# A change to a kernel

A Trainium2 kernel in Tile. Each change is traced through the code before it is run; then its result is given, and at the end why.

## The inputs

From the reference program:

~~~python
kernel_name = 'mk_seq_postln_d1_jaxref_r4_360aa1'
_drawn_inputs = setup_inputs
def setup_inputs(seed: int=0):
    np.random.seed(seed)
    _w = jnp.asarray
    def _L0_attn_setup():
        import math
        import jax, jax.numpy as jnp
        import numpy as np
        EPS_SUM = 1e-07
        EPS_NORM = 1e-12
        def _l2norm(x, axis):
            n = jnp.sqrt(jnp.sum(x * x, axis=axis, keepdims=True))
            return x / jnp.maximum(n, EPS_NORM)
        key = jax.random.key(seed)
        ks = jax.random.split(key, 5)
        b, N, C = (4, 1024, 256)
        x = jax.random.normal(ks[0], (b, N, C), dtype=jnp.float32)
        Wqkv = jax.random.normal(ks[1], (C, 3 * C), dtype=jnp.float32) / math.sqrt(C)
        bqkv = jax.random.normal(ks[2], (3 * C,), dtype=jnp.float32) * 0.01
        Wln = jax.random.normal(ks[3], (C, C), dtype=jnp.float32) / math.sqrt(C)
        bln = jax.random.normal(ks[4], (C,), dtype=jnp.float32) * 0.01
        return {'x': x, 'Wqkv': Wqkv, 'bqkv': bqkv, 'Wln': Wln, 'bln': bln}
    _L0_attn_in = _L0_attn_setup()
    def _L0_ffn_setup():
        import jax, jax.numpy as jnp
        import numpy as np
        B, S, D = (4, 1024, 256)
        E, H = (16, 128)
        key = jax.random.key(seed)
        k0, k1, k2, k3 = jax.random.split(key, 4)
        std = 1.0 / np.sqrt(D)
        input_tensor = jax.random.normal(k0, (B, S, D), dtype=jnp.float32)
        expert_sel = jax.random.normal(k1, (E, D), dtype=jnp.float32) * std
        keys = jax.random.normal(k2, (E, D, H), dtype=jnp.float32) * std
        values = jax.random.normal(k3, (E, H, D), dtype=jnp.float32) * (1.0 / np.sqrt(E * H))
        return {'input_tensor': input_tensor, 'expert_sel': expert_sel, 'keys': keys, 'values': values}
    _L0_ffn_in = _L0_ffn_setup()
    _d = {'L0_attn_x': _L0_attn_in['x'], 'L0_attn_Wqkv': _L0_attn_in['Wqkv'], 'L0_attn_bqkv': _L0_attn_in['bqkv'], 'L0_attn_Wln': _L0_attn_in['Wln'], 'L0_attn_bln': _L0_attn_in['bln'], 'L0_ffn_expert_sel': _L0_ffn_in['expert_sel'], 'L0_ffn_keys': _L0_ffn_in['keys'], 'L0_ffn_values': _L0_ffn_in['values']}
    _x0 = _d['L0_attn_x']
    _d['L0_attn_x'] = jax.random.normal(jax.random.fold_in(jax.random.key(seed), 1), (8, 1024, 256), dtype=_x0.dtype)
    del _x0
    return _d
def setup_inputs(seed=0):
    import zlib
    import numpy as np
    out = dict(_drawn_inputs(seed))
    spreads = {}
    factors = {'L0_attn_bln': 8.0}
    for name, (base, spread) in spreads.items():
        noise = np.random.default_rng([zlib.crc32(name.encode()), seed]).standard_normal(out[name].shape)
        drawn = base * np.exp(spread * noise) if base else spread * noise
        out[name] = jnp.asarray(drawn.astype(out[name].dtype))
    for name, factor in factors.items():
        out[name] = (out[name] * factor).astype(out[name].dtype)
    return out
~~~

## The kernel

This version passes the check below. Parts that the changes do not touch are left out, as marked.

~~~python
import heapq
import math
from contextlib import ExitStack
import concourse.bass as bass
import concourse.tile as tile
from concourse import mybir
from concourse._compat import with_exitstack
F32 = mybir.dt.float32
FR = mybir.dt.float32r
AF = mybir.ActivationFunctionType
ALU = mybir.AluOpType
AX = mybir.AxisListType
P = 128
D = 256
CH = 512
NE = 16
# ... lines 17 to 20 left out
LAG = 2
SOON = 3
EARLY = 14
WARM = 14
# ... lines 25 to 41 stand in the diff
        return 0.3 * count
    return count * ((n + (190 if plain else 340)) / 1200 + (0.19 if accum else 0))
def c_dve(n, count=1, fast=False, ptr=False):
    if n <= 8:
        return 0.165 * count
    return count * ((n / (2 if fast else 1) + 150) / 960 + (0.05 if ptr else 0))
# ... lines 48 to 51 left out
        self.tag, self.shape, self.dtype, self.name = tag, shape, dtype, name
        self.accesses, self.left, self.slot, self.ap = [], 0, None, None
# ... lines 54 to 64 left out
class Work:
# ... lines 66 to 72 left out
    def add(self, eng, cost, key, fn, r=(), w=(), port=False, after=()):
        t = Task()
        if len(eng) == 1:
            cost, fn, port = {eng: cost}, {eng: fn}, {eng: port}
        t.eng, t.cost, t.key, t.fn, t.port = eng, cost, key, fn, port
        t.id, t.deps, t.outs, t.bufs, t.news = len(self.tasks), set(after), [], {}, []
        for many, writes in ((r, False), (w, True)):
            for x in many:
                b, part = x if isinstance(x, tuple) else (x, None)
                for other, opart, owrites in b.accesses:
                    if (writes or owrites) and meet(part, opart) and other is not t:
                        t.deps.add(other)
                b.accesses.append((t, part, writes))
                t.bufs[b] = None
        for d in t.deps:
            d.outs.append(t)
        self.tasks.append(t)
        return t
    def pack(self, part, before, rank, release):
        free, port = {e: 0.0 for e in "TVSGD"}, {"V": 0.0, "G": 0.0}
        left = {t: len(before[t]) for t in part}
        after = {t: [] for t in part}
# ... lines 95 to 136 left out
        part = [t for t in self.tasks if t.tail is not None]
# ... lines 138 to 143 left out
        for _ in range(rounds):
# ... lines 145 to 152 left out
    def order(self):
        free = {e: 0.0 for e in "TVSGD"}
        port = {"V": 0.0, "G": 0.0}
        slot_free = {tag: [0.0] * n for tag, n in self.slots.items()}
# ... lines 157 to 162 left out
        for t in reversed(self.tasks):
            after = [o.tail for o in t.outs if o.tail is not None]
# ... lines 165 to 168 left out
        ready = {e: [] for e in free}
# ... lines 170 to 174 left out
        done_ids, at, dma, lanes = set(), 0, 0.0, []
        events, now, left = [0.0], 0.0, len(self.tasks)
        issued, first = [], sum(t.tail is not None for t in self.tasks)
        while left:
# ... lines 179 to 181 left out
            now = heapq.heappop(events)
# ... lines 183 to 185 left out
            while moved:
# ... lines 187 to 191 left out
                for e in free:
# ... lines 193 to 195 left out
                    for entry in ready[e]:
                        key, _, t, when = entry
                        if when > now + 1e-9 or key > limit or (best and (key, t.id) > best[:2]):
                            continue
                        if t.port[e] and port["G" if e == "V" else "V"] > now + 1e-9:
                            continue
                        if any(max(now, free[o]) + t.cost[o] < now + t.cost[e] + (0.6 if o == "S" else -0.05) for o in t.eng if o != e and e != "S"):
                            continue
                        if e == "G" and first and t.tail is None and t.port[e]:
                            continue
                        need = {}
                        for b in t.bufs:
                            if b.slot is None:
                                need[b.tag] = need.get(b.tag, 0) + 1
                        if any(sum(x <= now + 1e-9 for x in slot_free[g]) < k + (first > 0 and t.tail is None and g == "att") for g, k in need.items()):
                            continue
                        best = (key, t.id, entry)
                    if best is None:
                        if e == "T" and self.idle and issued and first and now > 0.4:
                            fill = Task()
                            fill.eng, fill.fn, fill.news, fill.start, fill.done = e, {e: self.idle}, [], now, now + 0.44
                            fill.cost, fill.key, fill.bufs, fill.tail = {e: 0.44}, 0, {}, None
# ... lines 218 to 269 left out
def attn_ffn_kernel(ctx, tc, x, xT, wqT, wk, wvT, wlnT, bcols, brows, selT, keys, values, outT):
    nc = tc.nc
    NCHK = x.shape[0] // CH
    V, S, G, T = nc.vector, nc.scalar, nc.gpsimd, nc.tensor
    ENG = {"V": V, "G": G}
    const = ctx.enter_context(tc.tile_pool(name="const", bufs=1))
    sb = ctx.enter_context(tc.tile_pool(name="sb", bufs=1))
# ... lines 277 to 279 left out
    add = work.add
    def sbuf(tag, shape, name, dtype=F32):
        return work.buf(tag, shape, dtype, name)
    def psum(name, tag="att"):
        return work.buf(tag, [P, CH], F32, name)
    def tiny(name):
        return work.buf("tiny", [P, 4], F32, name)
# ... lines 287 to 294 left out
    def mm_group(out, terms, first=True, last=True):
# ... lines 296 to 301 left out
    def newton(key, v, y, a, scale, r, w, n=CH):
# ... lines 303 to 311 left out
    def high(key, h, b, n, r, w, free=True):
        if free:
            add("VS", {"V": c_dve(n, fast=True), "S": c_act(n, plain=True)}, key,
                {"V": lambda: V.tensor_copy(h(), b()), "S": lambda: S.copy(h(), b())}, r=r, w=w, port={"V": True, "S": False})
        else:
            add("S", c_act(n, plain=True), key, lambda: S.copy(h(), b()), r=r, w=w)
    def apply(key, out, a, b, op, n, r, w, engines="VG"):
        fns = {e: (lambda e=e: ENG[e].tensor_tensor(out(), a(), b(), op)) for e in engines}
        cost = {"V": c_dve(n), "G": c_pool(n)}
        if len(engines) == 1:
            add(engines, cost[engines], key, fns[engines], r=r, w=w, port=True)
        else:
            add(engines, cost, key, fns, r=r, w=w, port={"V": True, "G": True})
    def spare(key):
        return "VG" if key < EARLY else "G"
    def along(col, n, m, rows=P):
        return col.rearrange("p (t o) -> p t o", o=1).to_broadcast([rows, n, m])
    def cbuf(name, shape, dtype=F32):
        return work.buf("const", shape, dtype, name)
    c_zero, c_eps, c_20ln2 = cbuf("c_zero", [P, 1]), cbuf("c_eps", [P, 1]), cbuf("c_20ln2", [P, 1])
    ones, one_r, ident = cbuf("ones", [P, P]), cbuf("one_r", [P, P], FR), cbuf("ident", [P, P])
    wkh, wkl, wqh, wql, wvlh, wvll, wyh, wyl = (
        cbuf(n, [P, 2, D], FR) for n in ("wkh", "wkl", "wqh", "wql", "wvlh", "wvll", "wyh", "wyl")
# ... lines 335 to 339 left out
    keyh, keyl, valh, vall = {}, {}, {}, {}
    S.preload_act_table_set("natural_log_exp_and_others")
    add("V", 0.4, -900, lambda: (V.memset(c_zero.ap, 0.0), V.memset(c_eps.ap, EPS_SUM),
                                 V.memset(c_20ln2.ap, 20.0 * math.log(2.0))), w=[c_zero, c_eps, c_20ln2])
    add("G", 0.3, -900, lambda: G.memset(ones.ap, 1.0), w=[ones])
# ... lines 345 to 351 stand in the diff
    def keep_warm():
        for _ in range(2):
# ... lines 354 to 360 stand in the diff
    def wpart(i):
        return (wqT, wk)[i].rearrange("(k p) n -> p k n", p=P)
    def row_means(m, src):
        n = src.shape[1]
        V.tensor_reduce(m[:, :n], src, AX.X, ALU.add)
        V.tensor_scalar(m[:, :n], m[:, :n], -1.0 / D, None, ALU.mult)
    def mean_of(key, b, n=2):
# ... lines 368 to 378 left out
                "V": lambda k=k: V.tensor_scalar(h[:, k], b[:, k], m[:, k : k + 1], None, ALU.add),
                "S": lambda k=k: S.activation(h[:, k], b[:, k], AF.Identity, bias=m[:, k : k + 1]),
            }, r=[b, m], w=[(h, k)], port={"V": True, "S": False})
            add("V", c_dve(D, ptr=True), key, lambda k=k: V.scalar_tensor_tensor(
                l[:, k], b[:, k], m[:, k : k + 1], f(h[:, k]), ALU.add, ALU.subtract), r=[b, m, (h, k)], w=[(l, k)], port=True)
    def centered(name, src, key, tag):
        t = psum(name + "_c", tag)
        def run(k):
            mm_group(t[:, k * D : (k + 1) * D], [(src[:, m, k * P : (k + 1) * P], ic[:, m, :]) for m in range(2)])
        for k in range(2):
            add("T", c_mm(D, 2, full=True), key, lambda k=k: run(k), r=[src, ic], w=[(t, k)])
        return t
    def halves(b):
        return b.rearrange("p (k d) -> p k d", k=2)
# ... lines 393 to 433 stand in the diff
            tk = slice((2 * g + j) * P, (2 * g + j + 1) * P)
            terms = []
            for k in range(2):
                terms += passes3(xh[c][:, k, tk], xl[c][:, k, tk], wh[:, k, :], wl[:, k, :])
# ... lines 438 to 442 left out
    def squares(key, q, g, s, src=None):
        def run(t):
            S.activation(q[:, t, :], q[:, t, :] if src is None else src[:, t % 2 * D : (t % 2 + 1) * D], AF.Square,
                         bias=c_zero.ap, accum_out=s[:, t : t + 1])
# ... lines 447 to 451 left out
    def u_k(c, key):
        b = c // PER_B
        even = c % PER_B == 0
# ... lines 455 to 462 stand in the diff
            if c < 2:
                add("T", c_mm(D, 14), key + g, lambda g=g, t=t: project(c, g, t, wkh, wkl, 1),
                    r=x_parts(c, g) + [wkh, wkl, rows, bhl], w=[t])
# ... lines 466 to 468 left out
            add("V", c_dve(CH), key + g + 0.5, lambda t=t, tt=tt: V.tensor_tensor(
                q[:, tt, :], t.ap.rearrange("p (j d) -> p j d", j=2), bkbc.ap.to_broadcast([P, 2, D]), ALU.add),
                r=[t, bkbc], w=[(q, tt)])
# ... lines 472 to 497 left out
            add("V", c_dve(CH), key + 8, lambda: V.tensor_tensor(asb[b].ap, t.ap, asb[b].ap, ALU.add), r=[t, asb[b]], w=[asb[b]])
        def sums(i, src, at):
            s0, s1 = (lambda: src[:, 0:2, :]), (lambda: src[:, 2:4, :])
            t0, t1, to = (lambda: src[:, 0, :]), (lambda: src[:, 1, :]), (lambda: a[:, i, :])
# ... lines 502 to 505 left out
            else:
                apply(at, t0, t0, t1, ALU.add, D, [src], [src], engines)
                apply(at, to, to, t0, ALU.add, D, [src, (a, i)], [(a, i)], engines)
        for i, src in enumerate((q, kss)):
            sums(i, src, key + 6 + i)
# ... lines 511 to 517 stand in the diff
        add("S", c_act(CH, plain=True), key, lambda: S.copy(ah.ap, as2(asb[b].ap)), r=[asb[b]], w=[ah])
        add("V", c_dve(CH), key + 0.3, lambda: V.tensor_tensor(al.ap, as2(asb[b].ap), f(ah.ap), ALU.subtract),
            r=[asb[b], ah], w=[al], port=True)
        def mcs():
            for i in range(4):
                cols = slice(i % 2 * P, (i % 2 + 1) * P)
# ... lines 524 to 537 left out
        def mmm(ct):
            cols = slice(ct * P, (ct + 1) * P)
# ... lines 540 to 553 left out
        def mlo():
            for ct in range(2):
                V.scalar_tensor_tensor(ml[b][:, ct, :], mt[:, ct * D : (ct + 1) * D], ky[:, ct : ct + 1],
                                       f(mh[b][:, ct, :]), ALU.mult, ALU.subtract)
        add("V", c_dve(D, 2, ptr=True), key + 2.6, mlo, r=[mt, ky, mh[b]], w=[ml[b]], port=True)
    q2h, q2l = {}, {}
# ... lines 560 to 566 stand in the diff
            if c < 2:
                add("T", c_mm(D, 14), key + g, lambda g=g, t=t: project(c, g, t, wqh, wql, 0),
                    r=x_parts(c, g) + [wqh, wql, rows, bhl], w=[t])
                squares(key + g + 0.7, q, g, s, t)
                continue
            add("T", c_mm(D, 12), key + g, lambda g=g, t=t: project(c, g, t, wqh, wql), r=x_parts(c, g) + [wqh, wql], w=[t])
            add("V", c_dve(CH), key + g + 0.5, lambda t=t, tt=tt: V.tensor_tensor(
                q[:, tt, :], t.ap.rearrange("p (j d) -> p j d", j=2), bqbc.ap.to_broadcast([P, 2, D]), ALU.add),
                r=[t, bqbc], w=[(q, tt)])
# ... lines 576 to 586 left out
        add("V", 0.17, key + 4.5, lambda: V.tensor_scalar(n2.ap, n2.ap, 1e-24, None, ALU.max), r=[n2], w=[n2])
# ... lines 588 to 606 left out
            add("V", c_dve(CH), key + 7.5 + ct * 0.2, lambda ct=ct, o=o: V.tensor_tensor(
                q2l[c][:, ct, :], o.ap, f(q2h[c][:, ct, :]), ALU.subtract), r=[o, (q2h[c], ct)], w=[(q2l[c], ct)])
    def colsum(sq, key, name):
        hl, t, s = sbuf("t2", [P, CH], name + "hl", FR), psum(name), sbuf("t2", [P, CH], name + "s")
        first, second = (lambda: sq[:, 0, :]), (lambda: sq[:, 1, :])
# ... lines 612 to 620 left out
    ych, ycl, v1, selt, selb = {}, {}, {}, {}, {}
    soon = []
    def gates_first(sq, key):
        yh, yl = ych[0], ycl[0]
        zt, gt = psum("zt"), psum("gt")
# ... lines 626 to 638 left out
        add("V", 0.17, key + 0.1, lambda: V.tensor_scalar(v.ap, tt[:, 0:4], 1.0 / D, EPS_LN, ALU.mult, ALU.add), r=[tt], w=[v])
        add("S", 0.35, key + 0.1, lambda: S.copy(zs[:, 1], zv(32)), r=[zt], w=[(zs, 1)])
        add("V", 0.23, key + 0.2, lambda: V.tensor_tensor(zs[:, 0], zv(0), zs[:, 1], ALU.add), r=[zt, (zs, 1)], w=[(zs, 0)])
# ... lines 642 to 650 left out
        add("V", 0.2, key + 0.6, lambda: V.tensor_scalar(zs[:, 0], zs[:, 0], 2.0**62, 1.0, ALU.min, ALU.add), r=[(zs, 0)], w=[(zs, 0)])
# ... lines 652 to 655 left out
        def out():
            V.tensor_tensor(zs[:, 0], zs[:, 0], a[:, 0], ALU.mult)
            V.scalar_tensor_tensor(a[:, 1], zs[:, 0], 2.0, a[:, 0], ALU.subtract, ALU.mult, reverse0=True)
        add("V", 0.46, key + 0.8, out, r=[(zs, 0), a], w=[(zs, 0), a])
        def turn():
            for j in range(4):
                T.transpose(gt[:NE, j * P : (j + 1) * P], a[:, 1, j, :], ident.ap)
        add("T", 0.5, key + 0.9, turn, r=[a, ident], w=[gt])
        gs = sbuf("t2", [P, CH], "gs")
# ... lines 665 to 673 stand in the diff
        b = c // PER_B
        ych[c], ycl[c] = yh, yl = [sbuf(t, [P, 2, CH], f"{t}{c}", FR) for t in ("ych", "ycl")]
        sq = sbuf("t4", [P, 2, CH], f"ysq{c}")
        def ymx(t, jt):
            cols = slice(jt * P, (jt + 1) * P)
            terms = []
            for k in range(2):
                terms += passes3(wyh[:, k, cols], wyl[:, k, cols], xh[c][:, k, :], xl[c][:, k, :])
            mm_group(t.ap, terms, last=False)
        def ymq(t, jt):
            cols = slice(jt * P, (jt + 1) * P)
            terms = []
            for k in range(2):
# ... lines 687 to 695 stand in the diff
            add("S", c_act(CH), k0 + 0.8, lambda t=t, jt=jt: S.activation(sq[:, jt, :], t.ap, AF.Square, bias=by[:, jt : jt + 1]),
                r=[t, by], w=[(sq, jt)])
            add("V", c_dve(CH, ptr=True), k0 + 0.9, lambda t=t, jt=jt: V.scalar_tensor_tensor(
                yl[:, jt, :], t.ap, by[:, jt : jt + 1], f(yh[:, jt, :]), ALU.add, ALU.subtract), r=[t, by, (yh, jt)], w=[(yl, jt)])
# ... lines 700 to 703 left out
            add("V", c_dve(CH), key + 8, lambda: V.tensor_scalar(v.ap, tot.ap, 1.0 / D, EPS_LN, ALU.mult, ALU.add), r=[tot], w=[v])
# ... lines 705 to 717 left out
        add("V", c_dve(CH), key + 1, lambda: V.tensor_tensor(z(), z0[:NE, :], z(), ALU.add), r=[z0, (gr, 1)], w=[(gr, 1)])
        tot = colsum(sq, key, f"yv{c}")
        v1[c] = v = sbuf("v1", [P, CH], f"v1_{c}")
        add("V", c_dve(CH), key + 1.6, lambda: V.tensor_scalar(v.ap, tot.ap, 1.0 / D, EPS_LN, ALU.mult, ALU.add), r=[tot], w=[v])
# ... lines 722 to 725 left out
        add("V", c_dve(CH), key + 0.8, lambda: V.tensor_tensor(z(), z(), a(), ALU.mult), r=[gr], w=[(gr, 1)], port=True)
        add("S", c_act(CH), key + 1.2, lambda: S.activation(z(), z(), AF.Exp, bias=c_zero[:NE], scale=-1.0), r=[(gr, 1), c_zero], w=[(gr, 1)])
        add("V", c_dve(CH, fast=True), key + 1.6, lambda: V.tensor_scalar(z(), z(), 2.0**62, 1.0, ALU.min, ALU.add),
            r=[(gr, 1)], w=[(gr, 1)], port=True)
        add("S", c_act(CH), key + 2, lambda: S.activation(a(), z(), AF.Ln, bias=c_zero[:NE]), r=[(gr, 1), c_zero], w=[(gr, 0)])
        add("S", c_act(CH), key + 2.1, lambda: S.activation(a(), a(), AF.Exp, bias=c_zero[:NE], scale=-1.0), r=[(gr, 0), c_zero], w=[(gr, 0)])
        add("V", c_dve(CH), key + 2.4, lambda: V.tensor_tensor(z(), z(), a(), ALU.mult), r=[gr], w=[(gr, 1)], port=True)
        add("V", c_dve(CH), key + 2.5, lambda: V.scalar_tensor_tensor(a(), z(), 2.0, a(), ALU.subtract, ALU.mult, reverse0=True),
            r=[gr], w=[(gr, 0)], port=True)
# ... lines 735 to 808 stand in the diff
        key = NE * (c + 1) + LAG - 0.5
        w, sq = sbuf("t4", [P, 2, CH], f"w{c}"), sbuf("t4", [P, 2, CH], f"wsq{c}")
        for v in range(2):
            add("V", c_dve(CH), key, lambda v=v: V.tensor_tensor(w[:, v, :], wps[c][v].ap, f(ych[c][:, v, :]), ALU.add),
                r=[wps[c][v], ych[c]], w=[(w, v)])
        for v in range(2):
            add("G", c_pool(CH), key + 0.5, lambda v=v: G.tensor_tensor(w[:, v, :], w[:, v, :], f(ycl[c][:, v, :]), ALU.add),
                r=[(w, v), ycl[c]], w=[(w, v)], port=True)
# ... lines 817 to 822 left out
        add("V", c_dve(CH), key, lambda: V.scalar_tensor_tensor(den(), v1[c].ap, D * EPS_LN, tot.ap, ALU.mult, ALU.add), r=[v1[c], tot], w=[(yb, 0)])
# ... lines 824 to 826 left out
        add("V", c_dve(2 * CH), key + 1.6, lambda: V.tensor_tensor(w.ap, w.ap, yb[:, 1:2, :].to_broadcast([P, 2, CH]), ALU.mult),
            r=[w, (yb, 1)], w=[w], port=True)
        add("D", 2.1, key + 2, lambda: nc.sync.dma_start(out=outv[:, :, c * CH : (c + 1) * CH], in_=w.ap), r=[w])
    def u_last(c):
        key = NE * (c + 1) + LAG - 0.5
        ysum, w, sq = (sbuf("t4", [P, 2, CH], f"{n}{c}") for n in ("ysum", "w", "wsq"))
        for v in range(2):
            add("G", c_pool(CH), key - 8, lambda v=v: G.tensor_tensor(ysum[:, v], f(ych[c][:, v]), f(ycl[c][:, v]), ALU.add),
                r=[ych[c], ycl[c]], w=[(ysum, v)], port=True)
# ... lines 836 to 842 left out
                    add("V", c_dve(n), key, lambda v=v: V.tensor_tensor(w[:, v, r], rest[v][:, :n], ysum[:, v, r], ALU.add),
                        r=[rest[v], (ysum, v)], w=[(w, (v, i))])
                else:
                    add("V", c_dve(n), key, lambda v=v: V.tensor_tensor(w[:, v, r], wps[c][v][:, r], ysum[:, v, r], ALU.add),
                        r=[wps[c][v], (ysum, v)], w=[(w, (v, i))])
# ... lines 848 to 851 left out
                    add("V", c_dve(n), key + 0.2, lambda v=v: V.tensor_tensor(ysum[:, v, n:], wps[c][v][:, n:], ysum[:, v, n:], ALU.add),
                        r=[wps[c][v]], w=[(ysum, v)])
# ... lines 854 to 857 left out
            add("V", c_dve(n), key + 0.3, lambda: V.scalar_tensor_tensor(yb[:, 0, r], v1[c][:, r], D * EPS_LN, t[:, :n], ALU.mult, ALU.add),
                r=[v1[c], t], w=[(yb, (0, i))])
# ... lines 860 to 874 left out
    def identity_less_mean():
        G.memset(ic.ap, -1.0 / D)
        for k in range(2):
            cols = slice(k * P, (k + 1) * P)
# ... lines 879 to 885 left out
    tokens_n(1, -95)
    sl = stage(-100, wlnT.rearrange("(k p) n -> p k n", p=P), "sl", "t2")
    svT = stage(-100, wvT.rearrange("(k p) n -> p k n", p=P), "svT", "v1")
# ... lines 889 to 896 stand in the diff
        V.tensor_scalar(mb[:, 0:1], mb[:, 0:1], -1.0 / D, None, ALU.mult)
    add("V", c_dve(D) + 0.17, -197, bias_mean, r=[brow], w=[mb])
    add("VS", {"V": c_dve(D, fast=True, ptr=True), "S": c_act(D)}, -196, {
# ... lines 900 to 905 left out
    def which():
# ... lines 907 to 917 left out
    def bias():
# ... lines 919 to 964 left out
    def steady(c):
        at = NE * c
# ... lines 967 to 979 left out
    u_weights(1, -8)
    u_k(2, -12)
    u_weights(2, 1)
# ... lines 983 to 990 stand in the diff
            for b in t.news:
                place(b)
            t.fn[t.eng]()
# ... lines 994 to 1022 left out
~~~

## The check

Each version is built for the chip and then run in the instruction-level simulator with its race detector on. The run must end, and the outputs must be finite and agree with the reference within bounds. A version can fail by a data race, a semaphore race, a deadlock, NaN or inf, wrong values, a read of memory that it has not written, or a refusal by the build. The simulator fills memory that was never written with NaN and refuses most reads of bytes that still belong to an earlier tile. Tile gives a tile its slot at its first write; tiles of one tag take their slots in the order in which the code first writes them, while other ready work may be reordered; a deadlock over slots is found when the kernel is built.

## Change 1, to the kernel above

~~~diff
--- before.py
+++ after.py
@@ -25,17 +25,21 @@
 WINDOW = 9
 AHEAD = 120
 HALVED = 4
+FAST_FROM = 2
+FAST_AT = 0.5
+EAGER = 5
+FAST_PAIRS = range(2, 8)
 SB_SLOTS = {
-    "ld4": 2, "xh": 2, "xl": 2, "nh": 1, "nl": 1, "k2h": 1, "k2l": 1, "q2h": 1, "q2l": 1, "ych": 2, "ycl": 2,
-    "sh": 3, "sl": 3, "selb": 4, "t4": 7, "t2": 3, "v1": 2, "g0": 4, "g1": 4, "g2": 4, "g3": 4, "acc": 1, "asb": 1, "mh": 1, "ml": 1, "tiny": 14,
+    "ld2": 3, "xh": 2, "xl": 2, "s4": 4, "ych": 2, "ycl": 2, "sh": 2, "sl": 2, "selb": 2, "t4": 7, "t2": 4,
+    "v1": 2, "g0": 4, "g1": 4, "g2": 4, "g3": 4, "acc": 1, "asb": 1, "mh": 1, "ml": 1, "tiny": 14,
 }
-PS_SLOTS = {"h": 3, "att": 3, "w0": 1, "w1": 1}
+PS_SLOTS = {"h": 4, "att": 2, "w0": 1, "w1": 1}
 def f(ap):
     return ap.bitcast(F32)
 def passes3(ah, al, bh, bl):
     return [(ah, bh), (ah, bl), (al, bh)]
 def c_mm(n, count=1, full=False):
-    one = max(0.110, 2 * n / 2400 if full else n / 2400 + 0.018)
+    one = max(0.105, 2 * n / 2400 + 0.003 if full else n / 2226 + 0.0035)
     return count * one * (2 if full else 1)
 def c_act(n, count=1, plain=False, accum=False):
     if n <= 8:
@@ -345,7 +349,7 @@
     add("G", 8.2, -60, lambda: G.affine_select(
         out=ident.ap, in_=ones.ap, pattern=[[-1, P]], compare_op=ALU.is_equal, fill=0.0, base=0, channel_multiplier=1,
     ), r=[ones], w=[ident])
-    pick = cbuf("pick", [P, SOON, P])
+    pick = sbuf("t2", [P, SOON, P], "pick")
     add("G", 0.5, -30, lambda: G.tensor_copy(pick[:NE], along(ident[:NE, 0:SOON], SOON, P, NE)), r=[ident], w=[pick])
     add("S", 0.3, -50, lambda: S.copy(one_r.ap, ones.ap), r=[ones], w=[one_r])
     warm = psum("warm", "w1")
@@ -354,7 +358,7 @@
             T.matmul(warm[:, :P], ones.ap, ones.ap, start=True, stop=True)
     add("T", 0.44, -800, keep_warm, r=[ones], w=[warm])
     work.idle = keep_warm
-    def stage(key, src, name, tag="selb"):
+    def stage(key, src, name, tag="sh"):
         b = sbuf(tag, [P, 2, D], name)
         add("D", 1.05, key, lambda: nc.sync.dma_start(out=b.ap, in_=src), w=[b])
         return b
@@ -393,41 +397,44 @@
     def high_low(key, t, h, l):
         add("S", c_act(CH, plain=True), key, lambda: S.copy(h.ap, halves(t.ap)), r=[t], w=[h])
         add("V", c_dve(CH), key, lambda: V.tensor_tensor(l.ap, halves(t.ap), f(h.ap), ALU.subtract), r=[t, h], w=[l])
-    xf, xh, xl, nf, nh, nl = {}, {}, {}, {}, {}, {}
+    xh, xl, nh, nl = {}, {}, {}, {}
     xTv = xT.rearrange("(k p) n -> p k n", p=P)
     def in_first(c, tag, other):
         return other if c == 1 else tag
     def tokens_x(c, key):
-        xf[c] = b = sbuf("g3" if c < 2 else "ld4", [P, 2, CH], f"xf{c}")
         xh[c], xl[c] = h, l = [sbuf(t, [P, 2, CH], f"{t}{c}", FR) for t in ("xh", "xl")]
-        n = 2 if c == 0 else 1
+        if c == 0:
+            b = sbuf("g3", [P, 2, CH], f"xf{c}")
+            for i in range(2):
+                w = slice(i * CH // 2, (i + 1) * CH // 2)
+                add("D", 1.05, key, lambda w=w: nc.sync.dma_start(out=b[:, :, w], in_=xTv[:, :, w]), w=[(b, i)])
+            for i in range(2):
+                w = slice(i * CH // 2, (i + 1) * CH // 2)
+                high(key + 1.2, lambda w=w: h[:, :, w], lambda w=w: b[:, :, w], CH, [(b, i)], [(h, i)])
+                apply(key + 1.5, lambda w=w: l[:, :, w], lambda w=w: b[:, :, w], lambda w=w: f(h[:, :, w]), ALU.subtract,
+                      CH, [(b, i), (h, i)], [(l, i)])
+            return
+        split(c, key, "xf", lambda s: xTv[:, s, c * CH : (c + 1) * CH], h, l, CH)
+    def split(c, key, name, src, h, l, width):
+        rows = h.shape[1]
+        n = 1 if c < 2 else 2
         for i in range(n):
-            w = slice(i * CH // n, (i + 1) * CH // n)
-            cols = slice(c * CH + w.start, c * CH + w.stop)
-            part = i if n > 1 else None
-            add("D", 2.1 / n, key, lambda w=w, cols=cols: nc.sync.dma_start(out=b[:, :, w], in_=xTv[:, :, cols]), w=[(b, part)])
-        for i in range(n):
-            w = slice(i * CH // n, (i + 1) * CH // n)
-            part = i if n > 1 else None
-            high(key + 1.2, lambda w=w: h[:, :, w], lambda w=w: b[:, :, w], 2 * CH // n, [(b, part)], [(h, part)], c < 2)
-            if n > 1:
-                apply(key + 1.5, lambda w=w: l[:, :, w], lambda w=w: b[:, :, w], lambda w=w: f(h[:, :, w]), ALU.subtract,
-                      2 * CH // n, [(b, part), (h, part)], [(l, part)])
-            else:
-                for k in range(2):
-                    apply(key + 1.5, lambda k=k: l[:, k], lambda k=k: b[:, k], lambda k=k: f(h[:, k]), ALU.subtract,
-                          CH, [b, h], [(l, k)], "V" if c < 2 else spare(key))
+            s = slice(i * rows // n, (i + 1) * rows // n)
+            part = None if n == 1 else i
+            b = sbuf("g3" if c < 2 else "ld2", [P, rows // n, width], f"{name}{c}_{i}")
+            add("D", 2.1 / n, key, lambda b=b, s=s: nc.sync.dma_start(out=b.ap, in_=src(s)), w=[b])
+            high(key + 1.2, lambda s=s: h[:, s], lambda b=b: b.ap, 2 * CH // n, [b], [(h, part)], c < 2)
+            for j in range(2 // n):
+                m = rows // 2
+                o = slice(j * m, (j + 1) * m) if n == 1 else slice(0, m)
+                to = slice(s.start + o.start, s.start + o.stop)
+                apply(key + 1.5, lambda to=to: l[:, to], lambda b=b, o=o: b[:, o], lambda to=to: f(h[:, to]), ALU.subtract,
+                      CH, [b, (h, part)], [(l, j if n == 1 else i)], "V" if c < 2 else spare(key))
     def tokens_n(c, key):
-        nf[c] = b = sbuf("g3" if c < 2 else "ld4", [P, 4, D], f"nf{c}")
-        nh[c] = h = sbuf(in_first(c, "nh", "ych"), [P, 4, D], f"nh{c}", FR)
-        nl[c] = l = sbuf(in_first(c, "nl", "ycl"), [P, 4, D], f"nl{c}", FR)
-        add("D", 2.1, key, lambda: nc.sync.dma_start(
-            out=b.ap, in_=x[c * CH : (c + 1) * CH, :].rearrange("(t p) d -> p t d", p=P)), w=[b])
-        high(key + 1.2, lambda: h.ap, lambda: b.ap, 2 * CH, [b], [h], c < 2)
-        for k in range(2):
-            s = slice(2 * k, 2 * k + 2)
-            apply(key + 1.5, lambda s=s: l[:, s], lambda s=s: b[:, s], lambda s=s: f(h[:, s]), ALU.subtract,
-                  CH, [b, h], [(l, k)], "V" if c < 2 else spare(key))
+        nh[c] = h = sbuf(in_first(c, "s4", "ych"), [P, 4, D], f"nh{c}", FR)
+        nl[c] = l = sbuf(in_first(c, "s4", "ycl"), [P, 4, D], f"nl{c}", FR)
+        src = x[c * CH : (c + 1) * CH, :].rearrange("(t p) d -> p t d", p=P)
+        split(c, key, "nf", lambda s: src[:, s], h, l, D)
     k2, k2h, k2l, acc, asb = {}, {}, {}, {}, {}
     def project(c, g, t, wh, wl, bias=None):
         for j in range(2):
@@ -455,8 +462,8 @@
         k2[c] = q = sbuf("t4", [P, 4, D], f"k2_{c}")
         s = tiny(f"ks{c}")
         kss = sbuf("t4", [P, 4, D], f"kss{c}")
-        k2h[c] = h = sbuf(in_first(c, "k2h", "ych"), [P, 4, D], f"k2h{c}", FR)
-        k2l[c] = l = sbuf(in_first(c, "k2l", "ycl"), [P, 4, D], f"k2l{c}", FR)
+        k2h[c] = h = sbuf(in_first(c, "s4", "ych"), [P, 4, D], f"k2h{c}", FR)
+        k2l[c] = l = sbuf(in_first(c, "s4", "ycl"), [P, 4, D], f"k2l{c}", FR)
         for g in range(2):
             tt = slice(2 * g, 2 * g + 2)
             t = psum(f"kp{c}_{g}", "h" if c == 0 else "att")
@@ -511,7 +518,7 @@
     mh, ml = {}, {}
     def u_m(b, key):
         cs, kn, ky, ka = (tiny(f"{n}{b}") for n in ("cs", "kn", "ky", "ka"))
-        ah, al = sbuf("k2h", [P, 2, D], f"ah{b}", FR), sbuf("k2l", [P, 2, D], f"al{b}", FR)
+        ah, al = sbuf("t2", [P, 2, D], f"ah{b}", FR), sbuf("t2", [P, 2, D], f"al{b}", FR)
         mh[b], ml[b] = sbuf("mh", [P, 2, D], f"mh{b}", FR), sbuf("ml", [P, 2, D], f"ml{b}", FR)
         t, pm, mt = psum(f"mc{b}"), psum(f"pm{b}"), sbuf("t2", [P, CH], f"mt{b}")
         as2 = lambda ap: ap.rearrange("p (k c) -> p k c", k=2)
@@ -560,7 +567,7 @@
     def u_q(c, key):
         q = sbuf("t4", [P, 4, D], f"q{c}")
         s, n2, y, a = (tiny(f"{n}{c}") for n in ("qs", "qn", "qy", "qa"))
-        q2h[c], q2l[c] = (sbuf(t, [P, 2, CH], f"{t}{c}", FR) for t in ("q2h", "q2l"))
+        q2h[c], q2l[c] = (sbuf("s4", [P, 2, CH], f"{t}{c}", FR) for t in ("q2h", "q2l"))
         for g in range(2):
             tt = slice(2 * g, 2 * g + 2)
             t = psum(f"qp{c}_{g}", "h" if c == 0 else "att")
@@ -665,9 +672,11 @@
         add("S", c_act(CH, plain=True), key + 1, lambda: S.copy(gs[:NE], gt[:NE, :]), r=[gt], w=[gs])
         for e in range(SOON):
             o = psum(f"gsp{e}")
-            selb[e] = u = sbuf("selb", [P, 1, CH], f"selb0_{e}")
+            if e % 2 == 0:
+                selb[0, e // 2] = sbuf("selb", [P, 2, CH], f"selb0_{e // 2}")
+            u = selb[0, e // 2]
             add("T", c_mm(CH, full=True), key + 1.1 + e, lambda e=e, o=o: T.matmul(o.ap, pick[:NE, e, :], gs[:NE], start=True, stop=True), r=[gs, pick], w=[o])
-            soon.append(add("S", c_act(CH, plain=True), key + 1.2 + e, lambda o=o, u=u: S.copy(u[:, 0, :], o.ap), r=[o], w=[u]))
+            soon.append(add("S", c_act(CH, plain=True), key + 1.2 + e, lambda o=o, u=u, e=e: S.copy(u[:, e % 2, :], o.ap), r=[o], w=[(u, e % 2)]))
         selt[0] = d = work.buf("dram", [NE, CH], F32, "sel0")
         add("D", 0.2, key + 1.1, lambda: nc.sync.dma_start(out=d.ap, in_=gs[:NE]), r=[gs], w=[d])
     def u_y(c, key):
@@ -687,9 +696,9 @@
                 terms += passes3(mh[b][:, k, cols], ml[b][:, k, cols], q2h[c][:, k, :], q2l[c][:, k, :])
             mm_group(t.ap, terms, first=False)
         for jt in range(2):
-            t = psum(f"yp{c}_{jt}")
+            t = psum(f"yp{c}_{jt}", "h" if c == 0 else "att")
             k0 = key + jt
-            add("T", c_mm(CH, 6), k0, lambda t=t, jt=jt: ymx(t, jt), r=[xh[c], xl[c], wyh, wyl], w=[t])
+            add("T", c_mm(CH, 6), k0, lambda t=t, jt=jt: ymx(t, jt), r=[xh[c], xl[c], wyh, wyl] + ([] if c == 0 else [mh[b], ml[b], q2h[c], q2l[c]]), w=[t])
             add("T", c_mm(CH, 6), k0 + 0.4, lambda t=t, jt=jt: ymq(t, jt), r=[mh[b], ml[b], q2h[c], q2l[c], t], w=[t])
             add("S", c_act(CH), k0 + 0.7, lambda t=t, jt=jt: S.activation(yh[:, jt, :], t.ap, AF.Identity, bias=by[:, jt : jt + 1]),
                 r=[t, by], w=[(yh, jt)])
@@ -735,74 +744,172 @@
         selt[c] = d = work.buf("dram", [NE, CH], F32, f"sel{c}")
         add("D", 0.2, key + 2.8, lambda: nc.sync.dma_start(out=d.ap, in_=a()), r=[gr], w=[d])
     def u_weights(g, key):
-        es = slice(4 * g, 4 * g + 4)
-        tag = "g2" if g == 0 else "ld4"
-        kst, vst = sbuf(tag, [P, 4, 2, P], f"kst{g}"), sbuf(tag, [P, 4, D], f"vst{g}")
         for to, name in ((keyh, "keyh"), (keyl, "keyl"), (valh, "valh"), (vall, "vall")):
             to[g] = sbuf(f"g{g}", [P, 4, 2, P] if to in (keyh, keyl) else [P, 4, D], f"{name}{g}", FR)
-        add("D", 2.1, key, lambda: nc.sync.dma_start(out=kst.ap, in_=keys[es].rearrange("e (k p) h -> p e k h", p=P)), w=[kst])
-        add("S", c_act(4 * D, plain=True), key + 1.2, lambda: S.copy(keyh[g].ap, kst.ap), r=[kst], w=[keyh[g]])
+        n = 1 if g == 0 else 2
+        size = 4 // n
+        for i in range(n):
+            here = slice(i * size, (i + 1) * size)
+            es = slice(4 * g + here.start, 4 * g + here.stop)
+            tag = "g2" if g == 0 else "ld2"
+            part = here if n > 1 else None
+            kst = sbuf(tag, [P, size, 2, P], f"kst{g}_{i}")
+            add("D", 2.1 / n, key, lambda kst=kst, es=es: nc.sync.dma_start(out=kst.ap, in_=keys[es].rearrange("e (k p) h -> p e k h", p=P)), w=[kst])
+            add("S", c_act(size * D, plain=True), key + 1.2, lambda kst=kst, here=here: S.copy(keyh[g][:, here], kst.ap), r=[kst], w=[(keyh[g], part)])
+            for j in range(2 // n):
+                two = slice(here.start + 2 * j, here.start + 2 * j + 2)
+                apply(key + 1.5, lambda two=two: keyl[g][:, two], lambda kst=kst, j=j: kst[:, 2 * j : 2 * j + 2], lambda two=two: f(keyh[g][:, two]),
+                      ALU.subtract, CH, [kst, (keyh[g], part)], [(keyl[g], two)], "V" if g == 0 else spare(key))
+        key += 1
+        for i in range(n):
+            here = slice(i * size, (i + 1) * size)
+            es = slice(4 * g + here.start, 4 * g + here.stop)
+            tag = "g2" if g == 0 else "ld2"
+            vst = sbuf(tag, [P, size, D], f"vst{g}_{i}")
+            add("D", 2.1 / n, key, lambda vst=vst, es=es: nc.sync.dma_start(out=vst.ap, in_=values[es].rearrange("e h v -> h e v")), w=[vst])
+            m = tiny(f"vst{g}_{i}_m")
+            for j in range(2 // n):
+                two = slice(2 * j, 2 * j + 2)
+                add("V", c_dve(CH), key + 1.2, lambda two=two, vst=vst, m=m: V.tensor_reduce(m[:, two], vst[:, two], AX.X, ALU.add), r=[vst], w=[(m, j)])
+            add("V", 0.17, key + 1.3, lambda m=m: V.tensor_scalar(m.ap, m.ap, -1.0 / D, None, ALU.mult), r=[m], w=[m])
+            for j in range(size):
+                e = here.start + j
+                add("S", c_act(D), key + 1.4, lambda j=j, e=e, vst=vst, m=m: S.activation(valh[g][:, e], vst[:, j], AF.Identity, bias=m[:, j : j + 1]),
+                    r=[vst, m], w=[(valh[g], e)])
+                add("V", c_dve(D, ptr=True), key + 1.8, lambda j=j, e=e, vst=vst, m=m: V.scalar_tensor_tensor(
+                    vall[g][:, e], vst[:, j], m[:, j : j + 1], f(valh[g][:, e]), ALU.add, ALU.subtract),
+                    r=[vst, m, (valh[g], e)], w=[(vall[g], e)], port=True)
+    sums_h, sums_l, th, tl = {}, {}, {}, {}
+    def u_sums(p, key):
+        g, e = p // 2, p % 2 * 2
+        h, l = sums_h[p], sums_l[p] = [cbuf(f"ks{n}{p}", [P, 3, P], FR) for n in "hl"]
+        b, u = sbuf("ld2", [P, 2, 2, P], f"ksr{p}"), sbuf("t2", [P, 4, P], f"ksu{p}")
+        add("D", 1.05, key, lambda: nc.sync.dma_start(out=b.ap, in_=keys[2 * p : 2 * p + 2].rearrange("e (k p) h -> p e k h", p=P)), w=[b])
+        a11, a12, a21, a22 = (lambda: b[:, 0, 0]), (lambda: b[:, 0, 1]), (lambda: b[:, 1, 0]), (lambda: b[:, 1, 1])
+        s = [lambda i=i: u[:, i] for i in range(4)]
+        for i, (x, y, op, r) in enumerate(((a21, a22, ALU.add, []), (s[0], a11, ALU.subtract, [(u, 0)]), (a12, s[1], ALU.subtract, [(u, 1)]),
+                                           (a11, a21, ALU.subtract, []))):
+            apply(key + 0.5 + 0.1 * i, s[i], x, y, op, P, [b] + r, [(u, i)], "G")
+        three, last = slice(0, 3), slice(e + 1, e + 2)
+        add("S", c_act(3 * P, plain=True), key + 1, lambda: S.copy(h.ap, u[:, three]), r=[u], w=[h])
+        add("S", c_act(P, plain=True), key + 1.1, lambda: S.copy(keyh[g][:, e + 1, 0], u[:, 3]), r=[u], w=[(keyh[g], last)])
+        apply(key + 1.5, lambda: l.ap, lambda: u[:, three], lambda: f(h.ap), ALU.subtract, 3 * P, [u, h], [l], "G")
+        apply(key + 1.6, lambda: keyl[g][:, e + 1, 0], lambda: u[:, 3], lambda: f(keyh[g][:, e + 1, 0]), ALU.subtract, P,
+              [u, (keyh[g], last)], [(keyl[g], last)], "G")
+    def u_t(c, key):
+        yh, yl, n = ych[c], ycl[c], CH // 2
+        y, u = sbuf("t4", [P, 2, CH], f"y{c}"), sbuf("t4", [P, 4, n], f"tu{c}")
+        th[c], tl[c] = (sbuf("t4", [P, 4, n], f"t{i}{c}", FR) for i in "hl")
+        for k in range(2):
+            apply(key, lambda k=k: y[:, k], lambda k=k: f(yh[:, k]), lambda k=k: f(yl[:, k]), ALU.add, CH, [yh, yl], [(y, k)], "G")
+        b11, b12, b21, b22 = (lambda i=i, j=j: y[:, i, j * n : (j + 1) * n] for i in range(2) for j in range(2))
+        t = [lambda i=i: u[:, i] for i in range(4)]
+        for i, (a, b, r) in enumerate(((b12, b11, [(y, 0)]), (b22, t[0], [(y, 1), (u, 0)]), (b22, b12, [y]), (b21, t[1], [(y, 1), (u, 1)]))):
+            apply(key + 0.5 + 0.1 * i, t[i], a, b, ALU.subtract, n, r, [(u, i)], "G")
+        h, l = th[c], tl[c]
+        add("S", c_act(4 * n, plain=True), key + 1, lambda: S.copy(h.ap, u.ap), r=[u], w=[h])
         for i in range(2):
             two = slice(2 * i, 2 * i + 2)
-            apply(key + 1.5, lambda two=two: keyl[g][:, two], lambda two=two: kst[:, two], lambda two=two: f(keyh[g][:, two]), ALU.subtract,
-                  CH, [kst, keyh[g]], [(keyl[g], i)], "V" if g == 0 else spare(key))
-        key += 1
-        add("D", 2.1, key, lambda: nc.sync.dma_start(out=vst.ap, in_=values[es].rearrange("e h v -> h e v")), w=[vst])
-        m = tiny(f"vst{g}_m")
+            apply(key + 1.2, lambda two=two: l[:, two], lambda two=two: u[:, two], lambda two=two: f(h[:, two]), ALU.subtract, CH, [u, h], [(l, i)], "VG")
+    wps, rest, before = {}, [], []
+    outv = outT.rearrange("(k p) n -> p k n", p=P)
+    def gates_of(c, p, first):
+        key = NE * c + 2 * p
+        if (c, p) not in selb:
+            selb[c, p] = sbuf("selb", [P, 2, CH], f"selb{c}_{p}")
+        for i in range(first, 2):
+            e = 2 * p + i
+            add("D", 1.05, key - 3 + i, lambda i=i, e=e: nc.sync.dma_start(out=selb[c, p][:, i : i + 1], in_=selt[c][e : e + 1, :].partition_broadcast(P)),
+                r=[selt[c]], w=[(selb[c, p], i)], after=soon if c == 0 else ())
+    def u_pair(c, p):
+        key = NE * c + 2 * p
+        if p == 0:
+            wps[c] = [psum(f"w{v}_{c}", f"w{v}") for v in range(2)]
+        gates_of(c, p, max(0, SOON - 2 * p) if c == 0 else 0)
+        sel = selb[c, p]
+        a, b = (sbuf(n, [P, 2, CH], f"{n}{c}_{p}", FR) for n in ("sh", "sl"))
+        if c >= FAST_FROM and p in FAST_PAIRS and not (c == NCHK - 1 and 2 * p >= NE - HALVED):
+            fast1(c, p, key, sel, a, b)
+        else:
+            for i in range(2):
+                plain1(c, 2 * p + i, key + i, sel, a, b)
         for i in range(2):
-            two = slice(2 * i, 2 * i + 2)
-            add("V", c_dve(CH), key + 1.2, lambda two=two: V.tensor_reduce(m[:, two], vst[:, two], AX.X, ALU.add), r=[vst], w=[(m, i)])
-        add("V", 0.17, key + 1.3, lambda: V.tensor_scalar(m.ap, m.ap, -1.0 / D, None, ALU.mult), r=[m], w=[m])
-        for i in range(4):
-            add("S", c_act(D), key + 1.4, lambda i=i: S.activation(valh[g][:, i], vst[:, i], AF.Identity, bias=m[:, i : i + 1]),
-                r=[vst, m], w=[(valh[g], i)])
-            add("V", c_dve(D, ptr=True), key + 1.8, lambda i=i: V.scalar_tensor_tensor(
-                vall[g][:, i], vst[:, i], m[:, i : i + 1], f(valh[g][:, i]), ALU.add, ALU.subtract),
-                r=[vst, m, (valh[g], i)], w=[(vall[g], i)], port=True)
-    wps, rest = {}, []
-    outv = outT.rearrange("(k p) n -> p k n", p=P)
-    def u_ffn(c, e):
-        key, g = NE * c + e, e // 4
-        if e == 0:
-            wps[c] = [psum(f"w{v}_{c}", f"w{v}") for v in range(2)]
-        yh, yl = ych[c], ycl[c]
-        if c == 0 and e < SOON:
-            sel = selb[e]
-        else:
-            sel = sbuf("selb", [P, 1, CH], f"selb{c}_{e}")
-            add("D", 1.05, key - 3, lambda: nc.sync.dma_start(out=sel.ap, in_=selt[c][e : e + 1, :].partition_broadcast(P)), r=[selt[c]], w=[sel], after=soon if c == 0 else ())
+            e = 2 * p + i
+            if c == NCHK - 1 and e >= NE - HALVED:
+                ffn2_halves(c, e, key + i, a, b)
+            else:
+                ffn2(c, e, key + i, a, b)
+    def gated(key, h, at, out, sel, a, b, reads):
+        add("V", c_dve(CH), key + 0.1, lambda: V.scalar_tensor_tensor(at(h.ap), at(h.ap), 0.0, out(sel), ALU.max, ALU.mult), r=[h] + reads(sel), w=[h])
+        add("S", c_act(CH, plain=True), key + 0.1, lambda: S.copy(out(a), at(h.ap)), r=[h], w=reads(a))
+        add("V", c_dve(CH), key + 0.1, lambda: V.tensor_tensor(out(b), at(h.ap), f(out(a)), ALU.subtract), r=[h] + reads(a), w=reads(b))
+    def plain1(c, e, key, sel, a, b):
+        g, yh, yl = e // 4, ych[c], ycl[c]
         h = psum(f"h{c}_{e}", "h")
         def ffn1():
             terms = []
             for k in range(2):
                 terms += passes3(keyh[g][:, e % 4, k, :], keyl[g][:, e % 4, k, :], yh[:, k, :], yl[:, k, :])
             mm_group(h.ap, terms)
-        add("T", c_mm(CH, 6), key, ffn1, r=[keyh[g], keyl[g], yh, yl], w=[h])
-        add("V", c_dve(CH), key + 0.1, lambda: V.scalar_tensor_tensor(h.ap, h.ap, 0.0, sel[:, 0, :], ALU.max, ALU.mult), r=[h, sel], w=[h])
-        halved = c == NCHK - 1 and e >= NE - HALVED
-        spare_room = halved and e == NE - 1
-        a, b = (sbuf("t2" if spare_room else n, [P, CH], f"{n}{c}_{e}", FR) for n in ("sh", "sl"))
-        add("S", c_act(CH, plain=True), key + 0.1, lambda: S.copy(a.ap, h.ap), r=[h], w=[a])
-        add("V", c_dve(CH), key + 0.1, lambda: V.tensor_tensor(b.ap, h.ap, f(a.ap), ALU.subtract), r=[h, a], w=[b])
-        def ffn2_half(part):
+        me = slice(e % 4, e % 4 + 1)
+        before[:] = [add("T", c_mm(CH, 6), key, ffn1, r=[(keyh[g], me), (keyl[g], me), yh, yl], w=[h], after=before)]
+        i = e % 2
+        gated(key, h, lambda ap: ap, lambda t: t[:, i], sel, a, b, lambda t: [(t, i)])
+    def fast1(c, p, key, sel, a, b):
+        g, e, n = p // 2, p % 2 * 2, CH // 2
+        key -= EAGER
+        yh, yl = ych[c], ycl[c]
+        x, y = psum(f"hx{c}_{p}", "h"), psum(f"hy{c}_{p}", "h")
+        p5 = sbuf("t2", [P, 1, n], f"p5_{c}_{p}")
+        key_ = lambda i, k: (keyh[g][:, e + i, k], keyl[g][:, e + i, k])
+        sum_ = lambda i: (sums_h[p][:, i], sums_l[p][:, i])
+        y_ = lambda k, j: (yh[:, k, j * n : (j + 1) * n], yl[:, k, j * n : (j + 1) * n])
+        t_ = lambda i: (th[c][:, i], tl[c][:, i])
+        left, right = slice(0, n), slice(n, CH)
+        def products(*which):
+            for out, w, r, first in which:
+                for i, (wi, ri) in enumerate(passes3(*w(), *r())):
+                    T.matmul(out(), wi, ri, start=first and i == 0, stop=True, skip_group_check=True)
+        pair = slice(e, e + 2)
+        old, new = [(keyh[g], pair), (keyl[g], pair)], [sums_h[p], sums_l[p]]
+        ys, ts = [yh, yl], [th[c], tl[c]]
+        x0, x1, y0, y1 = (lambda: x[:, left]), (lambda: x[:, right]), (lambda: y[:, left]), (lambda: y[:, right])
+        before[:] = [add("T", c_mm(n, 6), key, lambda: products((x0, lambda: sum_(0), lambda: t_(0), True), (x1, lambda: key_(0, 0), lambda: y_(0, 0), False)),
+                         r=old + new + ys + ts + [y], w=[x], after=before)]
+        add("S", c_act(n, plain=True), key + 0.02, lambda: S.copy(y0(), x1()), r=[x], w=[y])
+        add("S", c_act(n, plain=True), key + 0.03, lambda: S.copy(p5[:, 0], x0()), r=[x], w=[p5])
+        add("T", c_mm(n, 3), key + 0.04, lambda: products((x1, lambda: sum_(1), lambda: t_(1), False)), r=[x] + new + ts, w=[x])
+        add("T", c_mm(n, 3), key + 0.05, lambda: products((y0, lambda: key_(0, 1), lambda: y_(1, 0), False)), r=[y] + old + ys, w=[y])
+        add("S", c_act(n, plain=True), key + 0.05, lambda: S.copy(x0(), x1()), r=[x], w=[x])
+        add("T", c_mm(n, 6), key + 0.06, lambda: products((x1, lambda: key_(1, 0), lambda: t_(2), False), (x0, lambda: sum_(2), lambda: y_(1, 1), False)),
+            r=[x] + old + new + ys + ts, w=[x])
+        add("S", c_act(n, plain=True), key + 0.07, lambda: S.copy(y1(), x1()), r=[x], w=[y])
+        add("T", c_mm(n, 3), key + 0.08, lambda: products((y1, lambda: key_(1, 1), lambda: t_(3), False)), r=[y] + old + ts, w=[y])
+        halves_ = lambda ap: ap.rearrange("p (i n) -> p i n", i=2)
+        add("V", c_dve(CH), key + 0.09, lambda: V.tensor_tensor(halves_(x.ap), halves_(x.ap), p5.ap.to_broadcast([P, 2, n]), ALU.add), r=[x, p5], w=[x])
+        gated(key, y, halves_, lambda t: t[:, :, left], sel, a, b, lambda t: [t])
+        gated(key, x, halves_, lambda t: t[:, :, right], sel, a, b, lambda t: [t])
+    def ffn2_halves(c, e, key, a, b):
+        g, i = e // 4, e % 2
+        if e == NE - HALVED:
+            rest[:] = [psum(f"rest{v}") for v in range(2)]
+        def run(part):
             r = slice(part * CH // 2, (part + 1) * CH // 2)
-            for i, (w, x) in enumerate(((valh[g], a), (vall[g], a), (valh[g], b))):
+            for j, (w, x) in enumerate(((valh[g], a), (vall[g], a), (valh[g], b))):
                 for v in range(2):
                     out = rest[v][:, : CH // 2] if part else wps[c][v][:, r]
-                    T.matmul(out, w[:, e % 4, v * P : (v + 1) * P], x[:, r], start=part == 1 and e == NE - HALVED and i == 0,
-                             stop=e == NE - 1 and i == 2)
-        if halved:
-            if e == NE - HALVED:
-                rest[:] = [psum(f"rest{v}") for v in range(2)]
-            for part in range(2):
-                add("T", c_mm(CH // 2, 6), key + LAG + part * HALVED, lambda part=part: ffn2_half(part),
-                    r=[(valh[g], e % 4), (vall[g], e % 4), a, b], w=rest if part else wps[c])
-            return
-        def ffn2():
-            for i, (w, r) in enumerate(((valh[g], a), (vall[g], a), (valh[g], b))):
+                    T.matmul(out, w[:, e % 4, v * P : (v + 1) * P], x[:, i, r], start=part == 1 and e == NE - HALVED and j == 0,
+                             stop=e == NE - 1 and j == 2)
+        for part in range(2):
+            add("T", c_mm(CH // 2, 6), key + LAG + part * HALVED, lambda part=part: run(part),
+                r=[(valh[g], e % 4), (vall[g], e % 4), (a, i), (b, i)], w=rest if part else wps[c])
+    def ffn2(c, e, key, a, b):
+        g, i = e // 4, e % 2
+        def run():
+            for j, (w, r) in enumerate(((valh[g], a), (vall[g], a), (valh[g], b))):
                 for v in range(2):
-                    T.matmul(wps[c][v].ap, w[:, e % 4, v * P : (v + 1) * P], r.ap, start=e == 0 and i == 0, stop=e == NE - 1 and i == 2)
-        t = add("T", c_mm(CH, 6), key + LAG, ffn2, r=[(valh[g], e % 4), (vall[g], e % 4), a, b], w=wps[c])
+                    T.matmul(wps[c][v].ap, w[:, e % 4, v * P : (v + 1) * P], r[:, i], start=e == 0 and j == 0, stop=e == NE - 1 and j == 2)
+        t = add("T", c_mm(CH, 6), key + LAG, run, r=[(valh[g], e % 4), (vall[g], e % 4), (a, i), (b, i)], w=wps[c])
         if c == 0 and e < SOON:
             work.goals[t] = -2.8 * e
     def u_end(c):
@@ -889,8 +996,8 @@
     centered_rows(-199, sk, wkh, wkl)
     sq = stage(-70, wpart(0), "sq", "v1")
     add("D", 0.1, -70, lambda: nc.sync.dma_start(out=eft.ap, in_=selT.rearrange("(k p) e -> p k e", p=P)), w=[eft])
-    brow, mb = sbuf("selb", [P, 2, D], "brow"), tiny("brow_m")
-    bhl, rows0, rows = sbuf("selb", [P, 2, D], "bhl", FR), sbuf("t2", [P, 2, P], "rows0"), sbuf("selb", [P, 2, P], "rows", FR)
+    brow, mb = sbuf("sl", [P, 1, D], "brow"), tiny("brow_m")
+    bhl, rows0, rows = cbuf("bhl", [P, 1, D], FR), sbuf("t2", [P, 2, P], "rows0"), cbuf("rows", [P, 2, P], FR)
     add("D", 0.15, -197, lambda: nc.sync.dma_start(out=brow[:, 0], in_=brows), w=[brow])
     def bias_mean():
         V.tensor_reduce(mb[:, 0:1], brow[:, 0:1], AX.X, ALU.add)
@@ -983,8 +1090,13 @@
     u_weights(3, 5.5)
     for c in range(NCHK):
         steady(c)
-        for e in range(NE):
-            u_ffn(c, e)
+        if c >= FAST_FROM:
+            u_t(c, NE * c + FAST_AT)
+        for p in range(NE // 2):
+            u_pair(c, p)
+        if c == FAST_FROM - 1:
+            for p in FAST_PAIRS:
+                u_sums(p, NE * c + 2 * p + 3)
         (u_end if c < NCHK - 1 else u_last)(c)
     with tc.manual_schedule():
         for t in work.order():
~~~

### Trace

1. Inventory, in diff order.
   - Constants: `FAST_FROM = 2`, `FAST_PAIRS = range(2, 8)`. SBUF slots: `ld4`, `nh`, `nl`, `k2h`, `k2l`, `q2h`, `q2l` go; `ld2` 3 and `s4` 4 come. `sh`, `sl`, `selb` are 2 each, `t2` is 4. PSUM: `h` 4, `att` 2. `c_mm` cost changes.
   - `pick` moves from const to `t2`; `stage` defaults to tag `sh`.
   - For c ≥ 2, token loads go through `split` into `ld2` pieces of [P,1,CH] or [P,2,D].
   - `k2h`/`k2l`, `q2h`/`q2l` go to `s4`; `ah`/`al` go to `t2`.
   - Gates: `selb` tiles become [P,2,CH], keyed (c, p). `u_y` puts c=0 in `h`, and for the other chunks its first matmul names its later inputs.
   - `u_weights` is split in halves. New: `u_sums` (const `ksh{p}`, `ksl{p}`), `u_t` (four `t4` tiles), `u_pair`, `plain1`, `fast1`, `ffn2_halves`, `ffn2`.
   - `brow` goes to `sl`; `bhl` and `rows` go to const. The main loop calls the new functions.

2. PSUM banks: 4 + 2 + 1 + 1 = 8, each tile [P,512] fp32, 2 KiB. The total equals the eight banks.

3. Is the seven-product arithmetic right? Let A11, A12 be expert e at k=0, 1 and A21, A22 expert e+1. `u_sums` gives u0 = A21+A22 = S1, u1 = S1−A11 = S2, u2 = A12−S2 = S4, u3 = A11−A21 = S3. Only S3 replaces a key block, `keyh[g][:, e + 1, 0]`. `u_t` gives T1 = b12−b11, T2 = b22−T1, T3 = b22−b12 and b21−T2 = −T4. In `fast1`: x0 = S1·T1 = P5, x1 = A11·b11 = P1. Then y0 copies P1 and adds A12·b21, giving C11. x1 adds S2·T2 (U2); x0 copies U2. x1 adds S3·T3 (U3), x0 adds S4·b22. y1 copies U3 and adds A22·(−T4), giving C21. Adding P5 to both halves of x gives C12 and C22. The two `gated` calls write left halves from y and right halves from x. The algebra agrees.

4. Does a matmul with `start` false onto the ScalarE copy in y accumulate? The Trainium skill's PSUM page says ScalarE writes leave the bits alone, so the bits in y's bank must already be set. All `h` tenants in c=1 are `plain1` groups writing 512 columns: 16 tiles over 4 banks. A `fast1` x clears the bank and then writes columns 0–255 and 256–511, setting all again; a y tile clears nothing. So the bits are set whichever slot y gets. `skip_group_check=True` covers the unopened group.

5. Does p=2 of c=2 see S3 before `u_sums(2)` wrote it, or do c=1's plain matmuls see S3 too early? `u_sums` is added after all pairs of c=1. Its write to `(keyh[g], last)` conflicts with the c=0 and c=1 readers through slice `me`, and `fast1` reads `pair`, which meets `last`. The last chunk's final pairs are the problem candidate: c = NCHK−1, p=6 and 7 (2p ≥ 12) go to `plain1`, which reads `keyh[3][:, 1, 0]` and `keyh[3][:, 3, 0]`. `FAST_PAIRS` includes 6 and 7, so `u_sums(6)` and `u_sums(7)` replaced A21 with S3. `plain1(c, 13)` and `plain1(c, 15)` multiply `keyh[g][:, e % 4, k]` by y with k=0 being A11−A21. No printed line restores those blocks. For experts 13 and 15 of chunk 15 (8·1024/512 = 16 chunks) h would be (A11−A21)·y1 + A22·y2, a wrong finite value, unless the left-out lines between `u_t`'s region and the tail rewrite them; the diff's own hunks show none.

6. Correction to step 5's reach: it concerns values in one chunk of 16 only, yet those are two experts of 16 there, and it is reached only when the kernel builds.

7. Space. Bytes per partition, four-byte types, after the change:
   - `ld2` 3 × 2048 = 6144; `xh`, `xl` 4 × 4096 = 16384; `s4` 4 × 4096 = 16384; `ych`, `ycl` 16384; `sh`, `sl` 4 × 4096 = 16384.
   - `selb` 2 × 4096 = 8192; `t4` 7 × 4096 = 28672; `t2` 4 × 2048 = 8192; `v1` 4096.
   - `g0`–`g3` 16 × 4096 = 65536; `mh`, `ml` 4096; `asb` holds a [P,CH] sum, 2048. `tiny` at 14 × 16 is 224, or 448 padded to 32 bytes.
   Running sum: 71680 for the first group, 120832 through `v1`, 186368 with the g tags, 192512 with `mh`, `ml`, `asb`, 192960 with `tiny`.

8. Const, printed names only: eight weights [P,2,D] 16384; `ones`, `one_r`, `ident` 1536; `ksh`/`ksl` for six pairs, 12 × 3·128·4 = 18432; `bhl` 1024; `rows` 1024; three scalars 96. Sum 38496. Total 192960 + 38496 = 231456. The SBUF page gives 224 KiB active, 229376 bytes. The printed buffers alone exceed that by 2080, without `acc`, `bkbc` and `bqbc`. With those the total is about 237.7 KB.

9. Does the same count refuse the passing code? Before: `ld4` 8192, `xh`/`xl` 16384, six single tags 24576, `ych`/`ycl` 16384, `sh`/`sl` 12288, `selb` 8192, `t4` 28672, `t2` 6144, `v1` 4096, g tags 65536: 190464. With 6144 + 448 + 16384 + 1536 + `pick` 1536 + 96 it is 216608, and about 222.9 KB with `acc` and the biases. That fits in 229376 but not in the 208 KiB figure, so the builder must allow more than 208 KiB here. The change saves 4096 in tags and 1536 by `pick`, and adds 20480 of const: net +14848, against roughly 6.5 KB of room. Nothing printed frees a const tile.

10. Slots in `u_t`: y, tu, th, tl take four of seven `t4`. `th`/`tl` live through the chunk, leaving five for the rest; the deciding `order` lines are left out.

11. Operands: `S.copy` into PSUM is fp32, and the GpSimd work in `u_sums` and `u_t` touches SBUF only. The VectorE add reads x from PSUM and `p5` from SBUF, one PSUM input. These are legal.

12. Weighing. Two faults were found. The space fault is met first and does not depend on schedule: 18432 bytes of new key sums take SBUF past its physical 229376 bytes. The replaced A21 read by the last chunk's plain pairs would give wrong values if the kernel did build. The forecast is that the build finds no space. The residue of doubt lies in how the left-out placement code allots const tiles.

Verdict before the run: the build refuses it (chance of passing: 6 in 100).

### Result

The version was refused by the build.

~~~text
ValueError: Not enough space for pool "sb" with 190.4375 kb per partition, max_allocated=0 in MemoryType.SB. There was 181 kb per partition left
  Pool allocated at kernel.py:280
  line 1132, in kernel: attn_ffn_kernel(tc, *args, o)
~~~

## Trying a fix

Steps 8 and 9 found it: pool "sb" wants 190.4375 kb, 181 are left beside `const`. The 9.4375 kb short exceed three pairs' `ksh`/`ksl` (3 kb each), so four pairs must go. Dropping 6 and 7 also cures step 5's fault; 4 and 5 complete the 12.

~~~diff
--- before.py
+++ after.py
@@ -29,5 +29,5 @@
 FAST_AT = 0.5
 EAGER = 5
-FAST_PAIRS = range(2, 8)
+FAST_PAIRS = range(2, 4)
 SB_SLOTS = {
     "ld2": 3, "xh": 2, "xl": 2, "s4": 4, "ych": 2, "ycl": 2, "sh": 2, "sl": 2, "selb": 2, "t4": 7, "t2": 4,
~~~

Each dropped pair frees 3 kb of const, so 193 kb are left for the 190.4375 of "sb". Pairs 2 and 3 keep the seven-product path from chunk 2 on, and the halved experts of the last chunk read untouched keys. What remains open is what the refusal hid: the schedule over two `att` banks and seven `t4` slots, and the sums built on ScalarE copies in PSUM. These weigh moderately. Chance of passing: 66 in 100.

The patched version read memory that it had not written, or went out of bounds.

~~~text
RuntimeError: Attempt to read data for sbuf tensor vst1_0_m_686 (id: 111) accessed memory that's partially uninitialized
~~~

### A second try, on top of the first

The first fault is gone: the pools now fit, and the run shows a second fault that the refusal hid. `vst1_0_m` is the `tiny` tile [P, 4] of group 1, piece 0. For g above 0, `n` is 2 and `size` is 2, so `for j in range(2 // n)` runs once and `V.tensor_reduce` writes columns 0 and 1 only. The next line scales `m.ap`, all four columns, and reads two never written. Before the change, one load of four experts filled all four, as `n = 1` still does for g = 0. The scaling has to cover exactly the `size` columns that the reductions write and that the later `m[:, j : j + 1]` read. The other printed partial tiles hold: `selb0_1` gets its second column by DMA, and `mb` is sliced.

~~~diff
--- before.py
+++ after.py
@@ -772,5 +772,5 @@
                 two = slice(2 * j, 2 * j + 2)
                 add("V", c_dve(CH), key + 1.2, lambda two=two, vst=vst, m=m: V.tensor_reduce(m[:, two], vst[:, two], AX.X, ALU.add), r=[vst], w=[(m, j)])
-            add("V", 0.17, key + 1.3, lambda m=m: V.tensor_scalar(m.ap, m.ap, -1.0 / D, None, ALU.mult), r=[m], w=[m])
+            add("V", 0.17, key + 1.3, lambda m=m: V.tensor_scalar(m[:, :size], m[:, :size], -1.0 / D, None, ALU.mult), r=[m], w=[m])
             for j in range(size):
                 e = here.start + j
~~~

With `size` 2 the scaling touches columns 0 and 1, both reduced before it; with `size` 4 it touches all four as before. `size` does not change within a call, so every closure sees the right value. No space, slot or dependence changes. The risk left is in code not reached yet: the fast pairs' accumulation onto ScalarE copies in PSUM and the reads of `sums_h` and `th`, whose written ranges recount as complete. Chance of passing: 77 in 100.

The patched version passed the check.

The run confirms both patches together: the pools fit, and the scaling reads only written columns. It was not run on a chip. The patch cures both faults for the check and gives up four of six fast pairs. The second edit changes no output value: for `size` 2 no later printed line reads columns 2 and 3 of the mean tile, so it removes a read of unwritten bytes and not a wrong result. The first try's "four pairs must go" is too strong: with three gone, one 2 kb `ld2` slot would close the last 0.4375 kb, which no run tried. No run isolates step 5's fault.

## Why change 1 failed

The pool `sb` gets only what the constants leave. The 181 kb are what remains after `const`, and the 192960 bytes of step 7 with 2048 for `acc` make the request exactly. Before the change no key sums stood in `const`, and `bhl` and `rows` used `selb` slots, so both pools fitted. Of the growth, 18432 bytes are the tiles of `sums_h[p], sums_l[p]`, which do not shrink when a tag loses a slot. Keeping pairs 2 and 3 leaves 6144 bytes of them.

The second fault has its own rule: a VectorE operation may read only the columns of a tile that earlier work has written, whatever the width of the tile. When a loop that fills a [P, 4] tile is cut to half its turns, each reader of the whole tile must be cut with it, or the other columns must be written in some other way. Before the change, two reductions over four experts filled every column that `m.ap` names.

On a chip. The build refuses this version, so no program exists and nothing reaches a chip.

The trace in hindsight. The forecast of a refusal was right, and steps 7 to 9 decided it. Two round totals are off: step 8's "about 237.7 KB" recounts to 231456 + 4096 = 235552 bytes, and step 9's "about 222.9 KB" to 220704. Both guess the sizes of `bkbc` and `bqbc`. Step 9's "Nothing printed frees a const tile" is false: the diff moves `pick` out of `const`, and the same step counts its 1536 bytes as saved, so its net of 14848 stands. The message bears out step 9's "more than 208 KiB": 181 plus at least 38496 bytes of `const` exceeds 218 KiB.

Step 12's "Two faults were found" leaves one out. Step 1 notes that `u_weights` is split in halves, but no step follows the split to the scaling of the mean tile, which stopped the first patched version once it was built. Step 10 rested on left-out lines. Step 5's fault, S3 read by the last chunk's plain pairs, follows from the code but was never run: the patched version drops pairs 6 and 7, so those key blocks are no longer replaced.

To carry over. When a change adds tiles to a one-slot constant pool inside a loop, multiply them out in bytes and set them against what the shrunken slot table frees, because the later pool gets only what the constants leave. When it also cuts a load into pieces, check that each reader of a small side tile covers only columns that the shorter loop or some other earlier work has written.
